# A change to a kernel

A Trainium2 kernel in raw Bass. Each change is traced through the code before it is run; then its result is given, and at the end why.

## The inputs

From the reference program:

~~~python
kernel_name = 'mk_conv_preact_d4_conv_nhwc256_r4_08f536'
~~~

The reference program's inputs, by name, type and shape:

~~~text
x: float32 [8, 16, 16, 64]
L0_conv_weight: float32 [144, 16, 16]
L0_conv_bias: float32 [16, 16]
L0_conv_gamma: float32 [16]
L0_conv_beta: float32 [16]
L0_conv_alpha: float32 [1]
L1_conv_Wq: float32 [64, 64]
L1_conv_Wk: float32 [64, 64]
L1_conv_Wv: float32 [64, 64]
L1_conv_w_lr: float32 [64]
L1_conv_w_forget: float32 [64]
L1_conv_w_eta: float32 [64]
L1_conv_w1_0: float32 [64, 128]
L1_conv_w2_0: float32 [128, 64]
L1_conv_w1_1: float32 [64, 128]
L1_conv_w2_1: float32 [128, 64]
L2_conv_W_qkv: float32 [192, 64]
L3_conv_in_w: float32 [64, 192]
L3_conv_in_b: float32 [192]
L3_conv_out_w: float32 [64, 64]
L3_conv_out_b: float32 [64]
L3_conv_gamma: float32 [64]
L3_conv_beta: float32 [64]
~~~

## The kernel

This version passes the check below. Parts that the changes do not touch are left out, as marked.

~~~python
from contextlib import ExitStack
import numpy as np
import concourse.bass as bass
from concourse import mybir
F32 = mybir.dt.float32
BF16 = mybir.dt.bfloat16
ALU = mybir.AluOpType
ACT = mybir.ActivationFunctionType
AX_X = mybir.AxisListType.X
B, H, W, C = 8, 16, 16, 64
BH, J = 2, 4
HW = H * W
POS = J * HW
NT = 2 * POS
P = 128
E1 = 128
NS = H
TOK = B * W
NK = 9
PADW = H + 6
NHD = 8
BANK = 512
GEPS = 1e-5
GC = 0.044715
GS = float(np.sqrt(2.0 / np.pi))
EXP_PARTS = ((0, 4), (4, NK))
NORM_BANK = (7, 7, 5)
UP_BANKS = ((0, 1, 3, 7), (0, 1, 2, 3))
POOL_SET = {"zero": 1, "inv512": 2, "xpad": 3, "bd": 5, "kv": 7, "scan": 11}
MOMENTUM = ((0, BANK // 2), (0, 0), (2, BANK // 2), (2, 0))
GRAD_SCALE = 2.0 / (W * C)
MAX_LR = 0.1
CONST_COLS = {}
def _const_layout():
    at = 0
    for name, width in (("ident", P), ("pair_half", P), ("sum16", P), ("ones64", P), ("dup64", P),
                        ("center", C), ("center_t", P), ("half_sel", 2 * P), ("tok_sel", J * P), ("gate_scale", 2),
                        ("eps", 1), ("head_sum", 2 * 32)):
        CONST_COLS[name] = (at, at + width)
        at += width
    return at
NCONST = _const_layout()
PARAM_COLS = {}
def _param_layout():
    at = 0
    for name, width in (("conv_bias", 2), ("conv_gamma", 2), ("conv_beta", 2), ("conv_alpha", 1), ("wk", P), ("wv", P),
                        ("wq", P), ("gates", 6), ("mats_e", 3 * C), ("w1_0", E1), ("attn_q", P),
                        ("attn_k", P), ("attn_v", P), ("scan_w", 3 * P), ("scan_b", 3), ("out_w", P), ("out_b", 1),
                        ("ln_gamma", 1), ("ln_beta", 1)):
        PARAM_COLS[name] = (at, at + width)
        at += width
    return at
NPARAM = _param_layout()
def conv_attn_scan_kernel(nc, xs_d, band_d, const_d, param_d, out_d):
    ctx = ExitStack()
    with ctx:
        def sb(name, shape):
            return ctx.enter_context(nc.sbuf_tensor(name, shape, F32))
        sems = {}
        def sem(name):
            if name not in sems:
                sems[name] = ctx.enter_context(nc.semaphore(name))
            return sems[name]
        ps = ctx.enter_context(nc.psum_tensor("ps", [P, 8, BANK], F32))
# ... lines 65 to 67 left out
        def cst(name, rows=P):
            a, b = CONST_COLS[name]
            return const[0:rows, a:b]
        def par(name):
            a, b = PARAM_COLS[name]
            return param[:, a:b]
        ident = cst("ident")
        def carve(arena):
            at = [0]
            def take(*dims):
                n = int(np.prod(dims))
                flat = arena[:, at[0]:at[0] + n]
                at[0] += n
                if len(dims) == 1:
                    return flat
                names = "abc"[:len(dims)]
                return flat.rearrange(f"p ({' '.join(names)}) -> p {' '.join(names)}", **dict(zip(names, dims)))
            return take
# ... lines 86 to 121 left out
        keep_e = sb("keep_e", [P, NS * 8])
# ... lines 123 to 125 left out
        we = mem_cols(3, 8 * C)
        w10 = mem_cols(J * E1)
        wd = mem_cols(3, J * E1)
        qe = mem_cols(3, 8 * C)
        q10 = mem_cols(J * E1)
# ... lines 131 to 136 left out
        zero_bf = zero[:, 0:BANK // 2].bitcast(BF16)
# ... lines 138 to 170 left out
        def momentum(m, pairs=slice(0, 2)):
            bank, col = MOMENTUM[m]
            return ps[:, bank + pairs.start:bank + pairs.stop, col:col + BANK // 2]
        def two_banks(buf):
            return buf.rearrange("p (b n) -> p b n", b=2)
        th1 = ps[:, 4, P:2 * P]
        def acc_half(i):
            return slice(i * POS // 2, (i + 1) * POS // 2)
        ROW = W * (H + 1)
# ... lines 180 to 201 left out
        NWC = 4
        def seq_w(buf, lo, hi):
            return buf[:, :].rearrange("p (b w s) -> p b s w", w=W, s=H + 1)[:, lo:hi, 1:H + 1, :]
        def seq_b(buf, n):
            return buf[:, :].rearrange("p (w h s) -> p s h w", w=W, h=H)[:, 1 + 2 * n:3 + 2 * n]
        def seqs_b(buf, wc):
            n = W // NWC * H * (B + 1)
            return buf[:, wc * n:(wc + 1) * n]
        def bhw(ap, n=B):
            return ap.rearrange("p (b h w) -> p b h w", b=n, h=H)
        def shifted(buf, n):
            dy, dx = 3 * (n // 3), 3 * (n % 3)
            return buf[:, :, dy:dy + H, dx:dx + W]
        block = ctx.enter_context(nc.Block())
        @block.sync
        def _(sp):
            sp.dma_start(xs[:, :, :], xs_d).then_inc(sem("x_in"), 16)
            sp.dma_start(const[:, :], const_d).then_inc(sem("const_in"), 16)
            sp.dma_start(band[:, :], band_d).then_inc(sem("band_in"), 16)
            sp.dma_start(param[:, :], param_d).then_inc(sem("param_in"), 16)
            for q, half_ready in enumerate(("xo_ready", "xo_last")):
                sp.wait_ge(sem(half_ready), 1)
                sp.dma_start(out_d[:, q, :, :], xo[:, q, :, :]).then_inc(sem("out_done"), 16)
            sp.wait_ge(sem("out_done"), 32)
        @block.gpsimd
        def _(pool):
            pool.memset(zero[:, :], 0.0).then_inc(sem("pool_set"), 1)
            pool.memset(inv512[:, :], 1.0 / 512.0).then_inc(sem("pool_set"), 1)
            pool.memset(xpad[:, :, :, :], 0.0).then_inc(sem("pool_set"), 1)
            pool.memset(k_all[:, :], 0.0).then_inc(sem("pool_set"), 1)
            pool.memset(v_neg[:, :], 0.0).then_inc(sem("pool_set"), 1)
            pool.memset(kpad[:, :, :, :], 0.0).then_inc(sem("pool_set"), 1)
            pool.memset(vpad[:, :, :, :], 0.0).then_inc(sem("pool_set"), 1)
            pool.wait_ge(sem("const_in"), 16)
            pool.sem_inc(sem("pool_past"), 1)
            with pool.Fori(0, NS) as t:
                def kept_part(m, new):
                    pool.wait_ge(sem(new), t + 1)
                    pool.sem_inc(sem("pool_past"), 1)
                    pool.tensor_tensor(qe[:, m, :].rearrange("p (b d) -> p b d", b=8),
                                       we[:, m, :].rearrange("p (b d) -> p b d", b=8),
                                       keep_e[:, bass.ts(t, 8)].unsqueeze(2).broadcast_to([P, 8, C]),
                                       ALU.mult).then_inc(sem("kept_" + new), 1)
                def slope_factor(i, squared, ready, done):
                    pool.wait_ge(sem(squared), t + 1)
                    pool.sem_inc(sem("pool_past"), 1)
                    pool.tensor_scalar(z_e[:, i, :], z_sq[:, i, :], 6.0 * GC * GS, 2.0 * GS, ALU.mult, ALU.add).then_inc(sem("pool_link"), 1)
                    pool.wait_ge(sem(ready), t + 1)
                    pool.wait_ge(sem("pool_link"), 5 * t + 3 * i + 1)
                    pool.tensor_tensor(z_f[:, i, :], z_e[:, i, :], act_u[:, i, :], ALU.mult).then_inc(sem("pool_link"), 1)
                    pool.wait_ge(sem("pool_link"), 5 * t + 3 * i + 2)
                    pool.sem_inc(sem("pool_past"), 1)
                    pool.tensor_scalar(z_g[:, i, :], z_f[:, i, :], -1.0, None, ALU.add).then_inc(sem(done), 1)
                kept_part(1, "w11_new")
                pool.wait_ge(sem("w10_new"), 2 * t + 2)
                pool.sem_inc(sem("pool_past"), 1)
                pool.tensor_tensor(q10[:, :].rearrange("p (j e) -> p j e", j=J), w10[:, :].rearrange("p (j e) -> p j e", j=J),
                                   keep_d[:, bass.ts(t, J)].unsqueeze(2).broadcast_to([P, J, E1]),
                                   ALU.mult).then_inc(sem("kept_w10_new"), 1)
                slope_factor(0, "z0_sq", "u0_ready", "factor0")
                pool.wait_ge(sem("tanh0"), t + 1)
# ... lines 263 to 271 left out
            def separators(buf, length):
                pool.memset(buf[:, :].rearrange("p (n s) -> p n s", s=length + 1)[:, :, 0], 0.0).then_inc(sem("pool_set"), 1)
# ... lines 274 to 286 left out
            def scan_input(n):
                pool.wait_ge(sem("silu"), n + 1)
                pool.wait_ge(sem("lam_ready"), 2 * n + 2)
                pool.tensor_tensor(seq_w(inp, 2 * n, 2 * n + 2), bhw(rest)[:, 2 * n:2 * n + 2], bhw(silu)[:, 2 * n:2 * n + 2],
                                   ALU.mult).then_inc(sem("inp_ready"), 1)
            def both_along_h(n):
                cols = slice(2 * n * ROW, 2 * (n + 1) * ROW)
                pool.wait_ge(sem("scan_w"), n + 1)
                pool.tensor_tensor(sw[:, cols], sw[:, cols], rw[:, cols], ALU.add).then_inc(sem("pool_sum"), 1)
# ... lines 296 to 307 left out
        def _(act):
            act.preload_act_table_set("sqrt_and_others")
            act.wait_ge(sem("x_in"), 16)
            act.activation(sq[:, :, :], xs[:, :, :], ACT.Square).then_inc(sem("sq0"), 1)
            act.wait_ge(sem("const_in"), 16)
            act.wait_ge(sem("gvar0"), 1)
            act.activation(gst[:, 3, :], gst[:, 2, :], ACT.Sqrt, bias=cst("eps")).then_inc(sem("gstd0"), 1)
# ... lines 315 to 332 left out
            act.wait_ge(sem("kq_done"), 1)
            act.activation(sq[:, :, :], ps[:, 2:4, :], ACT.Square).then_inc(sem("kq_sq"), 1)
            act.preload_act_table_set("sqrt_and_others")
            act.activation(kraw[:, :], psf[:, 2 * BANK:4 * BANK], ACT.Copy).then_inc(sem("kraw"), 1)
            act.wait_ge(sem("kq_sum"), 1)
            act.activation(k_inv[:, :], ps[:, 0, 0:2 * J * BH], ACT.Sqrt).then_inc(sem("kq_norm"), 1)
            act.wait_ge(sem("kq_done"), 2)
            act.activation(sq[:, :, :], ps[:, 4:6, :], ACT.Square).then_inc(sem("kq_sq"), 1)
            act.wait_ge(sem("pool_set"), POOL_SET["bd"])
            act.wait_ge(sem("v_done"), 1)
            for b2 in range(BH):
                act.activation(v_neg[:, :].rearrange("p (t j g w) -> p g t j w", t=NS, j=J, g=BH)[64 * b2:64 * b2 + 64, b2],
                               psf[64 * b2:64 * b2 + 64, 6 * BANK:8 * BANK].rearrange("p (j t w) -> p t j w", j=J, t=NS),
                               ACT.Copy, scale=-1.0).then_inc(sem("v_ready"), 1)
            act.activation(qraw[:, :], psf[:, 4 * BANK:6 * BANK], ACT.Copy).then_inc(sem("qraw"), 1)
            act.wait_ge(sem("kq_sum"), 2)
            act.activation(q_inv[:, :], ps[:, 0, 2 * J * BH:4 * J * BH], ACT.Sqrt).then_inc(sem("kq_norm"), 1)
            act.preload_act_table_set("gelu_apprx_tanh_and_others")
            act.wait_ge(sem("kbd_ready"), 1)
            act.activation(k_now[:, :], k_all[:, 0:P], ACT.Copy).then_inc(sem("k_now"), 1)
            with act.Fori(0, NS) as t:
                def hidden(i, done, ready, squared):
                    act.wait_ge(sem(done), t + 1)
                    act.activation(act_u[:, i, :], ps[:, 4, P * i:P * i + P], ACT.Gelu_apprx_tanh).then_inc(sem(ready), 1)
                    act.activation(z_sq[:, i, :], ps[:, 4, P * i:P * i + P], ACT.Square).then_inc(sem(squared), 1)
                def tanh(i, out, y, th):
                    act.wait_ge(sem(y), t + 1)
                    act.activation(out, z_y[:, i, :], ACT.Tanh, scale=GS * GC).then_inc(sem(th), 1)
                def turned(m, tp, cp, scale=1.0):
                    act.wait_ge(sem(tp), t + 1)
                    act.activation(wd[:, m, :], ps[:, 6, :], ACT.Copy, scale=scale).then_inc(sem(cp), 1)
                def evicted(out, bank, col, done, ready):
                    act.wait_ge(sem(done), t + 1)
                    act.activation(out, ps[:, bank, col:col + P], ACT.Copy).then_inc(sem(ready), 1)
# ... lines 367 to 403 left out
            def spread_heads(n, slot):
                if n >= 2:
                    act.wait_ge(sem("att_tp"), n - 1)
                act.activation(attx[n % 2][:, :].rearrange("p (h d) -> p h d", d=C // NHD),
                               psf[:, 6 * BANK + slot * P:6 * BANK + (slot + 1) * P].unsqueeze(2).broadcast_to([P, P, C // NHD]),
                               ACT.Copy).then_inc(sem("attx_ready"), 1)
# ... lines 410 to 438 left out
            def root(q):
                act.wait_ge(sem("yvar"), 2 * q + 2)
                act.activation(yv[:, q * B:(q + 1) * B], yv[:, q * B:(q + 1) * B], ACT.Sqrt, scale=1.0 / C, bias=cst("eps"))\
                   .then_inc(sem("ystd"), 1)
# ... lines 443 to 450 left out
        def _(dve):
            linked = [0]
            def link(ins):
                linked[0] += 1
                ins.then_inc(sem("dve_link"), 1)
                dve.wait_ge(sem("dve_link"), linked[0])
# ... lines 457 to 461 left out
            def group_cols(row):
                return gst[:, row, :].rearrange("p (b g) -> p b g", b=B).unsqueeze(3).broadcast_to([P, B, C // 2, 2])
            def inner(q):
                return xpad[:, q, :, 1:C + 1].rearrange("p b (g k) -> p b g k", k=2)
            dve.wait_ge(sem("pool_set"), POOL_SET["xpad"])
            def less_mean(q):
                return dve.tensor_tensor(inner(q), xs[:, q, :].rearrange("p (b g k) -> p b g k", b=B, k=2), group_cols(0), ALU.subtract)
# ... lines 469 to 502 left out
            def group_norm(n):
                for j in (2, 3, 0, 1) if n == 2 else range(J):
                    if n == 2 and j == 0:
                        dve.wait_ge(sem("x3_ready"), 1)
                    src = xc
                    if n == 0:
                        if j == 0:
                            dve.wait_ge(sem("x1_tp"), 1)
                        if j == 2:
                            dve.wait_ge(sem("x1_ready"), 1)
                        src = psf[:, 2 * BANK:4 * BANK]
                    dve.bn_stats(nst[:, j, :], src[:, j * HW:(j + 1) * HW]).then_inc(sem("bn_part"), 1)
                if n == 0:
                    dve.wait_ge(sem("x1_ready"), 2)
                dve.wait_ge(sem("bn_part"), J * (n + 1))
                for j in range(J):
                    last = dve.bn_aggr(nmv[:, j, :], nst[:, j, :])
                link(last)
                link(dve.tensor_tensor(nsm[:, 4, :], nmv[:, :, 0], nmv[:, :, 0], ALU.mult))
                dve.tensor_copy(nsm[:, 6, :], nmv[:, :, 0])
                dve.tensor_tensor(nsm[:, 7, :], nsm[:, 4, :], nmv[:, :, 1], ALU.add).then_inc(sem("npart"), 1)
                dve.wait_ge(sem("ngroup"), n + 1)
                link(dve.tensor_copy(nsm[:, 0:2, :], ps[:, NORM_BANK[n], 0:2 * J].rearrange("p (s j) -> p s j", s=2)))
                link(dve.tensor_tensor(nsm[:, 3, :], nsm[:, 0, :], nsm[:, 0, :], ALU.mult))
                dve.tensor_tensor(nsm[:, 1, :], nsm[:, 1, :], nsm[:, 3, :], ALU.subtract).then_inc(sem("nvar"), 1)
                dve.wait_ge(sem("nstd"), n + 1)
                link(dve.reciprocal(nsm[:, 5, :], nsm[:, 2, :]))
                for j in range(J):
                    dve.tensor_scalar(xn[:, j * HW:(j + 1) * HW], xc[:, j * HW:(j + 1) * HW], nsm[:, 0, j:j + 1],
                                      nsm[:, 5, j:j + 1], ALU.subtract, ALU.mult).then_inc(sem("xn_ready"), 1)
            group_norm(0)
            for m, new in ((1, "w11_new"), (0, "w20_new"), (2, "w21_new")):
                dve.tensor_copy(qe[:, m, :].rearrange("p (b d) -> p b d", b=8),
                                par("mats_e")[:, m * C:(m + 1) * C].unsqueeze(1).broadcast_to([P, 8, C])).then_inc(sem("kept_" + new), 1)
            dve.tensor_copy(q10[:, :].rearrange("p (j e) -> p j e", j=J), par("w1_0").unsqueeze(1).broadcast_to([P, J, E1]))\
               .then_inc(sem("kept_w10_new"), 1)
            dve.wait_ge(sem("gate_sig"), 1)
            link(dve.tensor_reduce(gsum[:, :], gates[:, :].rearrange("p (n w) -> p n w", w=W), AX_X, ALU.add))
            dve.tensor_scalar(vals[:, :], gsum[:, :], cst("gate_scale", 6)[:, 0:1], cst("gate_scale", 6)[:, 1:2], ALU.mult, ALU.add)\
               .then_inc(sem("vals"), 1)
            dve.wait_ge(sem("kq_norm"), 1)
            link(dve.tensor_scalar(k_inv[:, :], k_inv[:, :], 1e-12, None, ALU.max))
            link(dve.reciprocal(k_inv[:, :], k_inv[:, :]))
            dve.tensor_copy(nrm[:, :].rearrange("p (n c) -> p n c", c=C),
                            k_inv[:, :].unsqueeze(2).broadcast_to([P, 2 * J * BH, C])).then_inc(sem("k_spread"), 1)
            dve.wait_ge(sem("pool_set"), POOL_SET["bd"])
            dve.wait_ge(sem("kraw"), 1)
            dve.wait_ge(sem("inv_tp"), 1)
            for b2 in range(BH):
                s = slice(64 * b2, 64 * b2 + 64)
                last = dve.tensor_tensor(kbd[:, :].rearrange("p (t j g w) -> p g t j w", t=NS, j=J, g=BH)[s, b2],
                                         kraw[s, :].rearrange("p (j t w) -> p t j w", j=J, t=NS),
                                         psf[s, 2 * BANK:4 * BANK].rearrange("p (j t w) -> p t j w", j=J, t=NS), ALU.mult)
            last.then_inc(sem("kbd_ready"), 1)
            dve.wait_ge(sem("coef_ps"), 1)
            for i, buf in ((0, eta_e), (1, keep_e)):
                dve.tensor_copy(buf[:, :].rearrange("p (t j g) -> p g j t", t=NS, j=J),
                                ps[:, 1, 128 * i:128 * i + 128].rearrange("p (g j t) -> p g j t", g=BH, j=J))
            for i, buf in ((0, eta_d), (1, keep_d)):
                dve.tensor_copy(buf[:, :].rearrange("p (t j) -> p j t", t=NS),
                                ps[:, 1, 256 + 64 * i:320 + 64 * i].rearrange("p (j t) -> p j t", j=J))
            dve.tensor_copy(lrn[:, :], ps[:, 1, 384:384 + NS]).then_inc(sem("coef_ready"), 1)
            dve.wait_ge(sem("kq_norm"), 2)
            link(dve.tensor_scalar(q_inv[:, :], q_inv[:, :], 1e-12, None, ALU.max))
            link(dve.reciprocal(q_inv[:, :], q_inv[:, :]))
            dve.tensor_copy(hf[:, :].rearrange("p (n c) -> p n c", c=C),
                            q_inv[:, :].unsqueeze(2).broadcast_to([P, 2 * J * BH, C])).then_inc(sem("q_spread"), 1)
            dve.wait_ge(sem("coef_ready"), 1)
            for grad in ("g10", "g21", "g11", "g20"):
                dve.wait_ge(sem(grad), 1)
            def updated(m, new, grad, count):
                dve.wait_ge(sem(grad), count)
                dve.wait_ge(sem("kept_" + new), count)
                dve.tensor_tensor(two_banks(we[:, m, :]), momentum(m), two_banks(qe[:, m, :]), ALU.add).then_inc(sem(new), 1)
            def updated_w10(half, count):
                dve.wait_ge(sem("g10"), count)
                dve.wait_ge(sem("kept_w10_new"), count)
                cols = slice(half * BANK // 2, (half + 1) * BANK // 2)
                dve.tensor_tensor(w10[:, cols], momentum(3, slice(half, half + 1)), q10[:, cols], ALU.add).then_inc(sem("w10_new"), 1)
            with dve.Fori(0, NS) as t:
                def mom_scale(m):
                    v = momentum(m)
                    if m < 3:
                        v = v.rearrange("p b (i d) -> p b i d", d=C)
                        eta = eta_e[:, bass.ts(t, 8)].rearrange("p (b i) -> p b i", b=2).unsqueeze(3).broadcast_to([P, 2, 4, C])
                    else:
                        v = v.rearrange("p b (i e) -> p b i e", e=E1)
                        eta = eta_d[:, bass.ts(t, J)].rearrange("p (b i) -> p b i", b=2).unsqueeze(3).broadcast_to([P, 2, 2, E1])
                    dve.tensor_tensor(v, v, eta, ALU.mult).then_inc(sem("scaled"), 1)
                def arg(i, squared, y):
                    dve.wait_ge(sem(squared), t + 1)
                    dve.scalar_tensor_tensor(z_y[:, i, :], z_sq[:, i, :], 1.0 / GC, ps[:, 4, P * i:P * i + P], ALU.add, ALU.mult)\
                       .then_inc(sem(y), 1)
                updated_w10(0, t + 1)
                updated_w10(1, t + 1)
                updated(1, "w11_new", "g20", t + 1)
                updated(0, "w20_new", "g20", t + 1)
                arg(0, "z0_sq", "y0")
                updated(2, "w21_new", "g21", t + 1)
                mom_scale(1)
                mom_scale(2)
                arg(1, "z1_sq", "y1")
                mom_scale(3)
# ... lines 606 to 610 left out
                dve.scalar_tensor_tensor(dz1[:, :], z_p[:, 1, :], -2.0, ps[:, 5, 2 * P:3 * P], ALU.add, ALU.mult).then_inc(sem("dz1_ready"), 1)
                mom_scale(0)
                dve.wait_ge(sem("tok_raw"), t + 1)
                dve.wait_ge(sem("du0_done"), t + 1)
                dve.scalar_tensor_tensor(dz0_tok[:, :], tok_raw[:, 2, :], -2.0, ps[:, 5, 3 * P:4 * P], ALU.add, ALU.mult)\
                   .then_inc(sem("dz0_ready"), 1)
            updated_w10(0, NS + 1)
            updated_w10(1, NS + 1)
            updated(1, "w11_new", "g20", NS + 1)
            updated(0, "w20_new", "g20", NS + 1)
            updated(2, "w21_new", "g21", NS + 1)
            dve.wait_ge(sem("qraw"), 1)
            dve.wait_ge(sem("inv_tp"), 2)
            dve.tensor_tensor(qt[:, :], qraw[:, :], psf[:, 4 * BANK:6 * BANK], ALU.mult).then_inc(sem("qt_ready"), 1)
            dve.wait_ge(sem("w11_new"), NS + 1)
            dve.wait_ge(sem("w20_new"), NS + 1)
            link(dve.tensor_reduce(wms[:, 0:2, :], we[:, 0:2, :].rearrange("p m (b d) -> p m d b", b=8), AX_X, ALU.add))
            dve.tensor_scalar(w11s[:, :, :], wms[:, 1, :].unsqueeze(1).broadcast_to([P, 2, C]), 1.0 / B, None, ALU.mult)
# ... lines 629 to 638 left out
            group_norm(1)
            dve.tensor_scalar(wout[0:C, :], par("out_w")[0:C, 0:C], par("ln_gamma")[0:C], None, ALU.mult).then_inc(sem("wout"), 1)
            dve.wait_ge(sem("pool_set"), POOL_SET["kv"] - 1)
            dve.wait_ge(sem("aqkv_done"), 1)
# ... lines 643 to 645 left out
            def gate_chunk(wc):
                n = W // NWC
                dve.wait_ge(sem("og_ready"), 4)
                dve.wait_ge(sem("sum_done"), wc + 1)
                dve.tensor_tensor(bhw(tot)[:, :, :, wc * n:(wc + 1) * n],
                                  ps[:, 4 + wc, :].rearrange("p (b w h) -> p b h w", b=B, w=n),
                                  bhw(og[:, :])[:, :, :, wc * n:(wc + 1) * n], ALU.mult).then_inc(sem("tot_ready"), 1)
# ... lines 653 to 659 left out
            for first, end in EXP_PARTS:
                dve.tensor_tensor(att[:, first:end, :], scores[:, first:end, :],
                                  mx[:, :].unsqueeze(1).broadcast_to([P, end - first, P]), ALU.subtract).then_inc(sem("sub_ready"), 1)
            dve.wait_ge(sem("av_ready"), 1)
            def att_cols_of(n):
                return psf[:, n % 3 * 2 * BANK:(n % 3 + 1) * 2 * BANK]
            def times_v(n):
                dve.wait_ge(sem("att_tp"), n + 1)
                if n >= 5 and n % 2:
                    dve.wait_ge(sem("odd_sum"), n // 2 - 1)
                if n >= 6 and n % 2 == 0:
                    dve.wait_ge(sem("even_sum"), n // 2 - 2)
                out = prod[1 + n // 2 % 2] if n % 2 else acc if n == 2 else prod[3] if n else prod[0]
                dve.tensor_tensor(bhw(out, J), bhw(att_cols_of(n), J), shifted(vpad, n), ALU.mult).then_inc(sem("pv_ready"), 1)
            def add_even(n):
                dve.wait_ge(sem("pv_ready"), n + 1)
                if n > 4:
                    dve.wait_ge(sem("even_sum"), n // 2 - 2)
                dve.tensor_tensor(acc[:, :], acc[:, :], prod[3], ALU.add).then_inc(sem("even_sum"), 1)
# ... lines 679 to 702 left out
            dve.tensor_tensor(xrow[:, :, :, :].rearrange("p q j (g c) -> p (q j g) c", c=C),
                              psf[:, 6 * BANK:8 * BANK].rearrange("p (n c) -> p n c", c=C),
                              bout[:, :].unsqueeze(1).broadcast_to([P, 16, C]), ALU.add).then_inc(sem("xrow_ready"), 1)
            def silu_chunk(n):
                cols = slice(n * BANK, (n + 1) * BANK)
                dve.wait_ge(sem("sig_ready"), n + 1)
                dve.scalar_tensor_tensor(silu[:, cols], ps[:, 4 + n, :], par("scan_b")[:, 1:2], sig_i[:, cols], ALU.add, ALU.mult)\
                   .then_inc(sem("silu"), 1)
            def scan_along_h(n):
                rows = slice(2 * n * ROW, 2 * (n + 1) * ROW)
                dve.wait_ge(sem("lam_ready"), 2 * n + 1)
                dve.wait_ge(sem("inp_ready"), n + 1)
                dve.tensor_tensor_scan(sw[:, rows], lam[:, rows], inp[:, rows], 0.0, ALU.mult, ALU.add)
                dve.tensor_tensor_scan(rw[:, rows][:, ::-1], lam[:, rows][:, ::-1], inp[:, rows][:, ::-1], 0.0, ALU.mult, ALU.add)\
                   .then_inc(sem("scan_w"), 1)
# ... lines 718 to 745 left out
            dve.tensor_tensor(xo[:, 1], xo[:, 1], xrow[:, 1], ALU.add).then_inc(sem("xo_last"), 1)
        @block.tensor
        def _(pe):
            def keep_warm(bank, n):
                for _ in range(n):
                    pe.matmul(ps[:, bank, :], zero_bf[:, 0:P], zero_bf[:, :], start=True, stop=True)
            pe.wait_ge(sem("pool_set"), POOL_SET["zero"])
            keep_warm(0, 7)
            pe.wait_ge(sem("pool_set"), POOL_SET["inv512"])
            pe.wait_ge(sem("x_in"), 16)
            for q in range(2):
                pe.matmul(ps[:, 0, :], inv512[:, :], xs[:, q, :], start=(q == 0), stop=(q == 1))
            pe.wait_ge(sem("sq0"), 1)
# ... lines 759 to 762 left out
            pe.wait_ge(sem("band_in"), 16)
            pe.wait_ge(sem("const_in"), 16)
            for m in range(2):
                for q in range(2):
# ... lines 767 to 784 left out
            def norm_group(n):
                pe.wait_ge(sem("npart"), n + 1)
                pe.matmul(ps[:, NORM_BANK[n], 0:2 * J], cst("pair_half"), nsm[:, 6:8, :].rearrange("p s j -> p (s j)"), start=True, stop=True)\
                  .then_inc(sem("ngroup"), 1)
# ... lines 789 to 791 left out
            def normalised(n, half):
                pe.wait_ge(sem("xn_ready"), n * J + (half + 1) * J // 2)
            def project(bank, w, src, norm=None):
                for n in range(2):
                    if norm is not None:
                        normalised(norm, n)
                    mm = pe.matmul(ps[:, bank + n, :], w, src[:, n * BANK:(n + 1) * BANK], start=True, stop=True)
                return mm
            for n in range(2):
                normalised(0, n)
                mm = pe.matmul(ps[0:6, n, :], par("gates"), xn[:, n * BANK:(n + 1) * BANK], start=True, stop=True)
            mm.then_inc(sem("gate_done"), 1)
            project(2, par("wk"), xn).then_inc(sem("kq_done"), 1)
            project(4, par("wq"), xn).then_inc(sem("kq_done"), 1)
            pe.wait_ge(sem("gate_sig"), 1)
            def square_sums(col):
                for i in range(2 * J):
                    mm = pe.matmul(ps[:, 0, col + BH * i:col + BH * i + BH], sq[:, i // J, (i % J) * P:(i % J + 1) * P],
                                   cst("ones64")[:, 0:P:64], start=True, stop=True)
                return mm
            def turn_all(at, src):
                for i in range(2 * J):
                    mm = pe.transpose(psf[:, at * BANK + i * P:at * BANK + (i + 1) * P], src[:, i * P:(i + 1) * P], ident)
                return mm
            pe.wait_ge(sem("kq_sq"), 1)
            square_sums(0).then_inc(sem("kq_sum"), 1)
            project(6, par("wv"), xn).then_inc(sem("v_done"), 1)
            pe.wait_ge(sem("kraw"), 1)
            pe.wait_ge(sem("k_spread"), 1)
            turn_all(2, nrm).then_inc(sem("inv_tp"), 1)
            keep_warm(1, 4)
            pe.wait_ge(sem("vals"), 1)
            for i, gate in ((0, 2), (1, 1)):
                for b2 in range(BH):
                    r = 3 * b2 + gate
                    pe.matmul(ps[:, 1, 128 * i + 64 * b2:128 * i + 64 * b2 + 64], const[0:6, r:r + 1].broadcast_to([6, P]),
                              vals[:, :], start=True, stop=True)
                pe.matmul(ps[:, 1, 256 + 64 * i:320 + 64 * i], cst("half_sel", 6)[:, i * P:(i + 1) * P], vals[:, :], start=True, stop=True)
            for j in range(J):
                mm = pe.matmul(ps[:, 1, 384:384 + NS], cst("tok_sel", 6)[:, j * P:(j + 1) * P], vals[:, j * NS:(j + 1) * NS],
                               start=(j == 0), stop=(j == J - 1))
            mm.then_inc(sem("coef_ps"), 1)
            pe.wait_ge(sem("kq_sq"), 2)
            pe.wait_ge(sem("kq_norm"), 1)
            square_sums(2 * J * BH).then_inc(sem("kq_sum"), 1)
            pe.wait_ge(sem("v_ready"), 2)
            keep_warm(6, 2)
            pe.wait_ge(sem("kbd_ready"), 1)
            for bank, grad in ((2, "g10"), (3, "g21"), (0, "g11"), (1, "g20")):
                if bank == 0:
                    pe.wait_ge(sem("kq_norm"), 2)
                    pe.wait_ge(sem("coef_ready"), 1)
                pe.matmul(ps[:, bank, :], zero_bf[:, 0:P], zero_bf[:, :], start=True, stop=True).then_inc(sem(grad), 1)
            pe.wait_ge(sem("v_ready"), 2)
            pe.wait_ge(sem("qraw"), 1)
            pe.wait_ge(sem("pool_set"), POOL_SET["bd"])
            with pe.Fori(0, NS) as t:
                def by_halves(bank, col, w, x, pairs=range(J)):
                    for j in pairs:
                        for h in range(2):
                            mm = pe.matmul(ps[64 * h:64 * h + 64, bank, col + 32 * j:col + 32 * j + 32],
                                           w[:, P * j + 64 * h:P * j + 64 * h + 64], x[:, 32 * j:32 * j + 32], start=True, stop=True)
                    return mm
                def by_image(bank, col, w, x):
                    for j in range(J):
                        for g in range(BH):
                            n = 32 * j + W * g
                            mm = pe.matmul(ps[64 * g:64 * g + 64, bank, col + n:col + n + W], w[:, P * j + 64 * g:P * j + 64 * g + 64],
                                           x[:, n:n + W], start=False, stop=True, skip_group_check=True)
                    return mm
                def begin(bank, col, x):
                    pe.matmul(ps[:, bank, col:col + P], ident, x, start=True, stop=False, skip_group_check=True)
                def turn(bank, col, x):
                    return pe.transpose(ps[:, bank, col:col + P], x, ident)
                def turn_weights(m):
                    for j in range(J):
                        mm = turn(6, P * j, we[:, m, P * j:P * j + P])
                    return mm
                def gradient(m, j, left, right):
                    bank, col = MOMENTUM[m]
                    col += P * (j % 2)
                    return pe.matmul(ps[:, bank + j // 2, col:col + P], left[32 * j:32 * j + 32, :], right[32 * j:32 * j + 32, :],
                                     start=False, stop=False, skip_group_check=True)
                pe.wait_ge(sem("k_now"), t + 1)
                pe.wait_ge(sem("w10_new"), 2 * t + 1)
                by_halves(4, 0, w10, k_now, (0, 1))
                pe.wait_ge(sem("w10_new"), 2 * t + 2)
                by_halves(4, 0, w10, k_now, (2, 3)).then_inc(sem("z0_done"), 1)
                pe.wait_ge(sem("w11_new"), t + 1)
                turn_weights(1).then_inc(sem("w11_tp"), 1)
                begin(5, 0, k_now[:, :])
                turn(7, 3 * P, k_now[:, :])
                pe.wait_ge(sem("w20_new"), t + 1)
                pe.wait_ge(sem("u0_ready"), t + 1)
                by_image(5, 0, we[:, 0, :], act_u[:, 0, :]).then_inc(sem("h1_ps"), 1)
                turn(7, 0, act_u[:, 0, :])
                pe.wait_ge(sem("w11_d"), t + 1)
                pe.wait_ge(sem("w21_new"), t + 1)
                turn_weights(2).then_inc(sem("w21_tp"), 1)
                pe.wait_ge(sem("y0"), t + 1)
                pe.wait_ge(sem("h1_ready"), t + 1)
                by_halves(4, P, wd[:, 1, :], h1bd).then_inc(sem("z1_done"), 1)
                turn(7, P, h1bd[:, :])
                begin(5, P, v_neg[:, bass.ts(t, P)])
                pe.matmul(ps[:, 5, P:2 * P], ident, h1bd[:, :], start=False, stop=False, skip_group_check=True)
                pe.wait_ge(sem("u1_ready"), t + 1)
                by_image(5, P, we[:, 2, :], act_u[:, 1, :]).then_inc(sem("h2_ps"), 1)
                pe.wait_ge(sem("w21_d"), t + 1)
                turn_weights(0).then_inc(sem("w20_tp"), 1)
                pe.wait_ge(sem("r_ready"), t + 1)
                by_halves(5, 2 * P, wd[:, 2, :], rbd).then_inc(sem("du1_done"), 1)
                turn(7, 2 * P, rbd[:, :]).then_inc(sem("lr_tp"), 1)
                pe.wait_ge(sem("slope1"), t + 1)
                begin(4, 3 * P, rbd[:, :])
                pe.wait_ge(sem("dz1_ready"), t + 1)
                by_image(4, 3 * P, we[:, 1, :], dz1).then_inc(sem("dh1_ps"), 1)
                pe.wait_ge(sem("tok_lr"), t + 1)
                turn(7, 0, act_u[:, 1, :])
                turn(7, P, dz1[:, :])
                pe.wait_ge(sem("slope0"), t + 1)
                turn(7, 2 * P, z_p[:, 0, :]).then_inc(sem("raw_tp"), 1)
                pe.wait_ge(sem("w20_d"), t + 1)
                pe.wait_ge(sem("dh1_ready"), t + 1)
                for j in range(J):
                    mm = pe.matmul(ps[32 * j:32 * j + 32, 5, 3 * P:4 * P], dhbd[:, 32 * j:32 * j + 32], wd[:, 0, P * j:P * j + P],
                                   start=True, stop=True)
                mm.then_inc(sem("du0_done"), 1)
                turn(6, 0, dhbd[:, :]).then_inc(sem("dh1_tp"), 1)
                u0_lr, h1_lr, r_lr, k_lr = (tok_lr[:, i, :] for i in range(4))
                u1_raw, dz1_raw = tok_raw[:, 0, :], tok_raw[:, 1, :]
                pe.wait_ge(sem("tok_raw"), t + 1)
                pe.wait_ge(sem("scaled"), 4 * t + 4)
                gradient(1, 0, dz1_raw, h1_lr)
                gradient(1, 2, dz1_raw, h1_lr)
                gradient(2, 1, u1_raw, r_lr)
                gradient(2, 3, u1_raw, r_lr).then_inc(sem("pe_round"), 1)
                pe.wait_ge(sem("pe_round"), 2 * t + 1)
                gradient(1, 1, dz1_raw, h1_lr)
                gradient(1, 3, dz1_raw, h1_lr).then_inc(sem("g11"), 1)
                gradient(2, 0, u1_raw, r_lr)
                gradient(2, 2, u1_raw, r_lr).then_inc(sem("g21"), 1)
                pe.wait_ge(sem("dz0_ready"), t + 1)
                pe.wait_ge(sem("dh_tok"), t + 1)
                gradient(3, 0, k_lr, dz0_tok)
                gradient(3, 2, k_lr, dz0_tok)
                gradient(0, 1, u0_lr, dh_tok)
                gradient(0, 3, u0_lr, dh_tok).then_inc(sem("pe_round"), 1)
                pe.wait_ge(sem("pe_round"), 2 * t + 2)
                gradient(3, 1, k_lr, dz0_tok)
                gradient(3, 3, k_lr, dz0_tok).then_inc(sem("g10"), 1)
                gradient(0, 0, u0_lr, dh_tok)
                gradient(0, 2, u0_lr, dh_tok).then_inc(sem("g20"), 1)
            pe.wait_ge(sem("w10_new"), 2 * NS + 2)
            for j in range(J):
                mm = pe.matmul(ps[:, 6, 0:E1], cst("dup64"), w10[:, j * E1:(j + 1) * E1], start=(j == 0), stop=(j == J - 1))
# ... lines 947 to 951 left out
            def up(w, src, i):
                for n in range(4):
                    bh, half = n // 2, n % 2
                    if i:
                        pe.wait_ge(sem("uf_ready"), 4 * i)
                    pe.matmul(ps[:, UP_BANKS[i][n], :], w[64 * bh:64 * bh + 64, :], src[64 * bh:64 * bh + 64, half * BANK:(half + 1) * BANK],
                              start=True, stop=True).then_inc(sem("zf_done"), 1)
            def down(w, bank, i):
                for n in range(4):
                    bh, half = n // 2, n % 2
                    pe.wait_ge(sem("uf_ready"), 4 * i + n + 1)
                    mm = pe.matmul(ps[64 * bh:64 * bh + 64, bank + half, :], w, uf[:, n * BANK:(n + 1) * BANK], start=True, stop=True)
                mm.then_inc(sem("hf_done"), 1)
            pe.wait_ge(sem("w11_new"), NS + 1)
            pe.wait_ge(sem("w20_new"), NS + 1)
            pe.wait_ge(sem("w21_new"), NS + 1)
            up(w10m, qt, 0)
            pe.wait_ge(sem("wm_sum"), 1)
            pe.transpose(ps[:, 6, 0:E1], w11s[:, :, :].rearrange("p g d -> p (g d)"), ident).then_inc(sem("wm_tp"), 1)
            down(wme[:, 0, :], 4, 0)
            pe.wait_ge(sem("wm_sum"), 2)
# ... lines 973 to 979 left out
            keep_warm(0, 5)
            project(2, par("attn_k"), xn, 1).then_inc(sem("aqkv_done"), 1)
            project(0, par("attn_q"), xn).then_inc(sem("aqkv_done"), 1)
            project(4, par("attn_v"), xn).then_inc(sem("aqkv_done"), 1)
            for n in range(NK):
                if n == NK - 1:
# ... lines 986 to 993 left out
            def turn_probs(slot, src):
                return pe.transpose(psf[:, 6 * BANK + slot * P:6 * BANK + (slot + 1) * P], src, ident)
# ... lines 996 to 1024 left out
            keep_warm(0, 5)
            def feature(f, n, bank):
                bh, half = n // 2, n % 2
                pe.matmul(ps[:, bank, :], par("scan_w")[64 * bh:64 * bh + 64, f * P:(f + 1) * P],
                          xn[64 * bh:64 * bh + 64, half * BANK:(half + 1) * BANK], start=True, stop=True).then_inc(sem("feat_done"), 1)
            for n in range(4):
                if n < 2:
# ... lines 1032 to 1072 left out
    def put(name, value):
        a, b = CONST_COLS[name]
        v = np.asarray(value, np.float32).reshape(-1, b - a)
        c[:v.shape[0], a:b] = v
# ... lines 1077 to 1103 left out
def _block_diag(m):
    out = np.zeros((2 * m.shape[0], 2 * m.shape[1]), np.float32)
    out[:m.shape[0], :m.shape[1]] = m
    out[m.shape[0]:, m.shape[1]:] = m
    return out
def kernel(x, L0_conv_weight, L0_conv_bias, L0_conv_gamma, L0_conv_beta, L0_conv_alpha, L1_conv_Wq, L1_conv_Wk, L1_conv_Wv,
# ... lines 1110 to 1121 left out
    def put(name, value):
        a, b = PARAM_COLS[name]
        blk[:, a:b] = np.asarray(value).reshape(P, b - a)
    def rows16(v):
        return np.repeat(np.asarray(v).reshape(2, 8), 16, axis=1).T
    def twice(m):
        return np.concatenate([np.asarray(m)] * 2, axis=0)
# ... lines 1129 to 1152 left out
    args = [nc.dram_tensor(n, a.shape, F32, kind="ExternalInput").ap() for n, a in arrays.items()]
    out = nc.dram_tensor("out", (P, 2, J, P), F32, kind="ExternalOutput").ap()
# ... lines 1155 to 1159 left out
~~~

## The check

Each version is built for the chip and then run in the instruction-level simulator with its race detector on. The run must end, and the outputs must be finite and agree with the reference within bounds. A version can fail by a data race, a semaphore race, a deadlock, NaN or inf, wrong values, a read of memory that it has not written, or a refusal by the build. The simulator fills memory that was never written with NaN and refuses most reads of bytes that still belong to an earlier tile.

## Change 1, to the kernel above

~~~diff
--- before.py
+++ after.py
@@ -532,10 +532,12 @@
                                       nsm[:, 5, j:j + 1], ALU.subtract, ALU.mult).then_inc(sem("xn_ready"), 1)
             group_norm(0)
             for m, new in ((1, "w11_new"), (0, "w20_new"), (2, "w21_new")):
-                dve.tensor_copy(qe[:, m, :].rearrange("p (b d) -> p b d", b=8),
-                                par("mats_e")[:, m * C:(m + 1) * C].unsqueeze(1).broadcast_to([P, 8, C])).then_inc(sem("kept_" + new), 1)
-            dve.tensor_copy(q10[:, :].rearrange("p (j e) -> p j e", j=J), par("w1_0").unsqueeze(1).broadcast_to([P, J, E1]))\
-               .then_inc(sem("kept_w10_new"), 1)
+                w_or_kept = qe if m == 2 else we
+                dve.tensor_copy(w_or_kept[:, m, :].rearrange("p (b d) -> p b d", b=8),
+                                par("mats_e")[:, m * C:(m + 1) * C].unsqueeze(1).broadcast_to([P, 8, C]))\
+                   .then_inc(sem("kept_" + new if m == 2 else new), 1)
+            dve.tensor_copy(w10[:, :].rearrange("p (j e) -> p j e", j=J), par("w1_0").unsqueeze(1).broadcast_to([P, J, E1]))\
+               .then_inc(sem("w10_new"), 2)
             dve.wait_ge(sem("gate_sig"), 1)
             link(dve.tensor_reduce(gsum[:, :], gates[:, :].rearrange("p (n w) -> p n w", w=W), AX_X, ALU.add))
             dve.tensor_scalar(vals[:, :], gsum[:, :], cst("gate_scale", 6)[:, 0:1], cst("gate_scale", 6)[:, 1:2], ALU.mult, ALU.add)\
@@ -568,7 +570,7 @@
             dve.tensor_copy(hf[:, :].rearrange("p (n c) -> p n c", c=C),
                             q_inv[:, :].unsqueeze(2).broadcast_to([P, 2 * J * BH, C])).then_inc(sem("q_spread"), 1)
             dve.wait_ge(sem("coef_ready"), 1)
-            for grad in ("g10", "g21", "g11", "g20"):
+            for grad in ("g21", "m_zero"):
                 dve.wait_ge(sem(grad), 1)
             def updated(m, new, grad, count):
                 dve.wait_ge(sem(grad), count)
@@ -593,10 +595,6 @@
                     dve.wait_ge(sem(squared), t + 1)
                     dve.scalar_tensor_tensor(z_y[:, i, :], z_sq[:, i, :], 1.0 / GC, ps[:, 4, P * i:P * i + P], ALU.add, ALU.mult)\
                        .then_inc(sem(y), 1)
-                updated_w10(0, t + 1)
-                updated_w10(1, t + 1)
-                updated(1, "w11_new", "g20", t + 1)
-                updated(0, "w20_new", "g20", t + 1)
                 arg(0, "z0_sq", "y0")
                 updated(2, "w21_new", "g21", t + 1)
                 mom_scale(1)
@@ -614,10 +612,10 @@
                 dve.wait_ge(sem("du0_done"), t + 1)
                 dve.scalar_tensor_tensor(dz0_tok[:, :], tok_raw[:, 2, :], -2.0, ps[:, 5, 3 * P:4 * P], ALU.add, ALU.mult)\
                    .then_inc(sem("dz0_ready"), 1)
-            updated_w10(0, NS + 1)
-            updated_w10(1, NS + 1)
-            updated(1, "w11_new", "g20", NS + 1)
-            updated(0, "w20_new", "g20", NS + 1)
+                updated_w10(0, t + 1)
+                updated_w10(1, t + 1)
+                updated(1, "w11_new", "g20", t + 1)
+                updated(0, "w20_new", "g20", t + 1)
             updated(2, "w21_new", "g21", NS + 1)
             dve.wait_ge(sem("qraw"), 1)
             dve.wait_ge(sem("inv_tp"), 2)
@@ -749,6 +747,9 @@
             def keep_warm(bank, n):
                 for _ in range(n):
                     pe.matmul(ps[:, bank, :], zero_bf[:, 0:P], zero_bf[:, :], start=True, stop=True)
+            def fill(bank, col, n, times=1):
+                for _ in range(times):
+                    pe.matmul(ps[:, bank, col:col + n], zero_bf[:, 0:P], zero_bf[:, 0:n], start=True, stop=True, skip_group_check=True)
             pe.wait_ge(sem("pool_set"), POOL_SET["zero"])
             keep_warm(0, 7)
             pe.wait_ge(sem("pool_set"), POOL_SET["inv512"])
@@ -804,8 +805,8 @@
             project(2, par("wk"), xn).then_inc(sem("kq_done"), 1)
             project(4, par("wq"), xn).then_inc(sem("kq_done"), 1)
             pe.wait_ge(sem("gate_sig"), 1)
-            def square_sums(col):
-                for i in range(2 * J):
+            def square_sums(col, rows=range(2 * J)):
+                for i in rows:
                     mm = pe.matmul(ps[:, 0, col + BH * i:col + BH * i + BH], sq[:, i // J, (i % J) * P:(i % J + 1) * P],
                                    cst("ones64")[:, 0:P:64], start=True, stop=True)
                 return mm
@@ -819,7 +820,12 @@
             pe.wait_ge(sem("kraw"), 1)
             pe.wait_ge(sem("k_spread"), 1)
             turn_all(2, nrm).then_inc(sem("inv_tp"), 1)
-            keep_warm(1, 4)
+            pe.wait_ge(sem("kq_sq"), 2)
+            pe.wait_ge(sem("kq_norm"), 1)
+            for part in range(4):
+                fill(0, 64, BANK - 64)
+                mm = square_sums(2 * J * BH, range(2 * part, 2 * part + 2))
+            mm.then_inc(sem("kq_sum"), 1)
             pe.wait_ge(sem("vals"), 1)
             for i, gate in ((0, 2), (1, 1)):
                 for b2 in range(BH):
@@ -831,19 +837,18 @@
                 mm = pe.matmul(ps[:, 1, 384:384 + NS], cst("tok_sel", 6)[:, j * P:(j + 1) * P], vals[:, j * NS:(j + 1) * NS],
                                start=(j == 0), stop=(j == J - 1))
             mm.then_inc(sem("coef_ps"), 1)
-            pe.wait_ge(sem("kq_sq"), 2)
-            pe.wait_ge(sem("kq_norm"), 1)
-            square_sums(2 * J * BH).then_inc(sem("kq_sum"), 1)
-            pe.wait_ge(sem("v_ready"), 2)
-            keep_warm(6, 2)
-            pe.wait_ge(sem("kbd_ready"), 1)
-            for bank, grad in ((2, "g10"), (3, "g21"), (0, "g11"), (1, "g20")):
-                if bank == 0:
-                    pe.wait_ge(sem("kq_norm"), 2)
-                    pe.wait_ge(sem("coef_ready"), 1)
-                pe.matmul(ps[:, bank, :], zero_bf[:, 0:P], zero_bf[:, :], start=True, stop=True).then_inc(sem(grad), 1)
             pe.wait_ge(sem("v_ready"), 2)
             pe.wait_ge(sem("qraw"), 1)
+            keep_warm(6, 3)
+            pe.wait_ge(sem("kbd_ready"), 1)
+            for bank in (2, 3):
+                mm = pe.matmul(ps[:, bank, :], zero_bf[:, 0:P], zero_bf[:, :], start=True, stop=True)
+            mm.then_inc(sem("g21"), 1)
+            pe.wait_ge(sem("kq_norm"), 2)
+            pe.wait_ge(sem("coef_ready"), 1)
+            for bank in (0, 1):
+                mm = pe.matmul(ps[:, bank, :], zero_bf[:, 0:P], zero_bf[:, :], start=True, stop=True)
+            mm.then_inc(sem("m_zero"), 1)
             pe.wait_ge(sem("pool_set"), POOL_SET["bd"])
             with pe.Fori(0, NS) as t:
                 def by_halves(bank, col, w, x, pairs=range(J)):
@@ -872,15 +877,18 @@
                     col += P * (j % 2)
                     return pe.matmul(ps[:, bank + j // 2, col:col + P], left[32 * j:32 * j + 32, :], right[32 * j:32 * j + 32, :],
                                      start=False, stop=False, skip_group_check=True)
+                fill(7, 0, BANK, 2)
                 pe.wait_ge(sem("k_now"), t + 1)
                 pe.wait_ge(sem("w10_new"), 2 * t + 1)
                 by_halves(4, 0, w10, k_now, (0, 1))
                 pe.wait_ge(sem("w10_new"), 2 * t + 2)
                 by_halves(4, 0, w10, k_now, (2, 3)).then_inc(sem("z0_done"), 1)
+                fill(7, 0, BANK)
                 pe.wait_ge(sem("w11_new"), t + 1)
                 turn_weights(1).then_inc(sem("w11_tp"), 1)
                 begin(5, 0, k_now[:, :])
                 turn(7, 3 * P, k_now[:, :])
+                fill(7, 0, 2 * P)
                 pe.wait_ge(sem("w20_new"), t + 1)
                 pe.wait_ge(sem("u0_ready"), t + 1)
                 by_image(5, 0, we[:, 0, :], act_u[:, 0, :]).then_inc(sem("h1_ps"), 1)
@@ -894,6 +902,7 @@
                 turn(7, P, h1bd[:, :])
                 begin(5, P, v_neg[:, bass.ts(t, P)])
                 pe.matmul(ps[:, 5, P:2 * P], ident, h1bd[:, :], start=False, stop=False, skip_group_check=True)
+                fill(7, 2 * P, P, 2)
                 pe.wait_ge(sem("u1_ready"), t + 1)
                 by_image(5, P, we[:, 2, :], act_u[:, 1, :]).then_inc(sem("h2_ps"), 1)
                 pe.wait_ge(sem("w21_d"), t + 1)
@@ -903,6 +912,7 @@
                 turn(7, 2 * P, rbd[:, :]).then_inc(sem("lr_tp"), 1)
                 pe.wait_ge(sem("slope1"), t + 1)
                 begin(4, 3 * P, rbd[:, :])
+                fill(4, 2 * P, P, 3)
                 pe.wait_ge(sem("dz1_ready"), t + 1)
                 by_image(4, 3 * P, we[:, 1, :], dz1).then_inc(sem("dh1_ps"), 1)
                 pe.wait_ge(sem("tok_lr"), t + 1)
@@ -911,6 +921,7 @@
                 pe.wait_ge(sem("slope0"), t + 1)
                 turn(7, 2 * P, z_p[:, 0, :]).then_inc(sem("raw_tp"), 1)
                 pe.wait_ge(sem("w20_d"), t + 1)
+                fill(6, P, 3 * P)
                 pe.wait_ge(sem("dh1_ready"), t + 1)
                 for j in range(J):
                     mm = pe.matmul(ps[32 * j:32 * j + 32, 5, 3 * P:4 * P], dhbd[:, 32 * j:32 * j + 32], wd[:, 0, P * j:P * j + P],
@@ -925,6 +936,7 @@
                 gradient(1, 2, dz1_raw, h1_lr)
                 gradient(2, 1, u1_raw, r_lr)
                 gradient(2, 3, u1_raw, r_lr).then_inc(sem("pe_round"), 1)
+                fill(7, 0, 2 * P)
                 pe.wait_ge(sem("pe_round"), 2 * t + 1)
                 gradient(1, 1, dz1_raw, h1_lr)
                 gradient(1, 3, dz1_raw, h1_lr).then_inc(sem("g11"), 1)
@@ -936,6 +948,7 @@
                 gradient(3, 2, k_lr, dz0_tok)
                 gradient(0, 1, u0_lr, dh_tok)
                 gradient(0, 3, u0_lr, dh_tok).then_inc(sem("pe_round"), 1)
+                fill(7, 0, 2 * P)
                 pe.wait_ge(sem("pe_round"), 2 * t + 2)
                 gradient(3, 1, k_lr, dz0_tok)
                 gradient(3, 3, k_lr, dz0_tok).then_inc(sem("g10"), 1)
~~~

### Trace

1. The diff, hunk by hunk.
 - DVE start values: m = 1 and m = 0 go into `we` with increments of `w11_new` and `w20_new`. m = 2 stays in `qe` with `kept_w21_new`. `w10` is written in place of `q10`, with `w10_new` raised by 2.
 - DVE before the loop: waits `g21` and `m_zero` at 1, no longer `g10`, `g11`, `g20`.
 - DVE loop head: four updates removed. DVE loop tail: the same four with count t + 1. After the loop only `updated(2, ...)` stays.
 - PE: new helper `fill`, and `square_sums` takes `rows`.
 - PE: `keep_warm(1, 4)` goes. The second square sums (bank 0, columns 16 to 31) move before `vals`, with fills of bank 0 columns 64 to 511.
 - PE: the zeroing of banks 2, 3 raises `g21` once, and that of banks 0, 1 raises `m_zero`. `keep_warm(6, 3)` comes after `qraw`.
 - PE loop: fills in bank 7, bank 4 columns 256 to 383, and bank 6 columns 128 to 511.

2. Counts of `w10_new`. The start copy gives 2. Trip 0 on PE waits for 1 and 2. The tail of trip 0 makes 4, and trip 1 waits for 3 and 4. After trip 15 the value is 34, and PE waits `2 * NS + 2` = 34. A middle trip, t = 7, waits for 16, which is 2 plus seven tails of 2. The counts agree. The Trainium skill's overview says compute semaphores increment by 1. Whether an increment of 2 is refused is not shown by any line, so it remains a small open risk.

3. Counts of `w11_new` and `w20_new`: 1 at the start, t + 2 after the tail of trip t, 17 at the end. The later waits for `NS + 1` = 17 are met. The Pool's `kept_w11_new` reaches t + 1 in trip t, and the tail asks t + 1. `kept_w10_new` does the same. For `g10` and `g20` the initial increment is gone, PE gives t + 1 in trip t, and the tail asks t + 1. `g21` and `kept_w21_new` keep their initial 1 and meet t + 1 at trips 0, 7 and 15, and 17 after the loop. No deadlock follows from these. A wait on `g11` in the omitted lines would be off by one, but none is printed.

4. Do the tail updates overwrite weights still in use? PE reads `w10` before `z0_done`, and `we[:, 0]` in `turn_weights(0)`. Both precede the accumulations that raise `g10` and `g20`, and matmuls complete in order. Pool reads are covered by `dve.wait_ge(sem("kept_" + new), count)`. This closes.

5. Does the DVE touch momentum banks while PE writes them? `momentum(3)` is banks 2 and 3. After `g10` the remaining gradients are `gradient(0, 0)` and `gradient(0, 2)` in banks 0 and 1. The updates of banks 0 and 1 wait for `g20`. In trip 0, `updated(2)` reads banks 2 and 3 behind `g21` = 1, and `mom_scale(1)` has `m_zero`. Closed.

6. New early square sums: `sq` is complete at `kq_sq` 2, and bank 0 is last read by ACT for `k_inv`, covered by `kq_norm` 1. ACT reads the new sums only after `kq_sum` 2. The fills start at column 64, away from columns 0 to 31, and come before the last increment. Each start clears written-bits only, and the sums are single matmuls that do not accumulate. The gate matmuls' bank 0 result has been read by `gate_sig`. Closed.

7. Fills in the loop. `fill(7, 0, BANK, 2)` at the head of trip t overwrites transposes of trip t − 1. Their readers are omitted, but PE had waited `tok_raw` and `dh_tok` before its last gradients, so those reads look finished. The fill at bank 4 columns 256 to 383 starts after `begin(4, 3 * P, ...)`, whose result `by_image` accumulates at columns 384 to 511. As the PSUM page of the Trainium skill states, a starting matmul clears the written-bits of the whole bank for the quadrants it touches. Question: does `by_image` then overwrite the identity term instead of adding? `fill` has `start=True`, covers all 128 partitions, and lies in the same 2 KiB bank 4. The following `by_image(4, 3 * P, we[:, 1, :], dz1)` has `start=False`, so it finds the bits clear and overwrites. The term `rbd` is therefore lost from dh1. This is a definite wrong-value fault.

8. The same question for the other accumulating groups: `begin(5, 0, ...)` and `begin(5, P, ...)` are in bank 5, while the neighbouring fills are in bank 7. The momentum banks 0 to 3 get no fill in the loop. Only the bank 4 case of step 7 is hit.

9. Who orders the Pool's reads? In the old code `w11_new` first rose in `updated(1, ...)`, after the DVE had written `keep_e` and passed `coef_ready`. Now it rises at the start copy. The Pool's printed path is `pool.wait_ge(sem("const_in"), 16)`, a `sem_inc`, then `kept_part(1, "w11_new")`, whose wait in trip 0 is for 1. It then reads `keep_e[:, bass.ts(t, 8)]`. No wait on `coef_ready` stands between, and no line is omitted there.

10. When is `keep_e` written? By the DVE copy from `ps[:, 1, ...]`, after `vals`, `kbd_ready` and `coef_ps`, all later in DVE order than the start copy that released the Pool. The Pool's read and the DVE's write are joined by nothing. The following Pool read of `keep_d`, behind `w10_new` at 2, is free in the same way. The Pool can reach both long before the writes, so in the simulator the bytes may also be the unwritten NaN fill. `keep_e` is its own SBUF tensor from `sb("keep_e", ...)`, so no earlier content stands in.

11. Weighing. Steps 9 and 10 give an unordered read and write in SBUF in the first trip, present on every schedule, met before the loop work of PE begins. The lost `rbd` term of step 7 would surface only in final values. The same fault could also be seen as unwritten or NaN data, but with the race detector on, the missing order between Pool read and DVE write is the likeliest first report. The forecast is a data race on `keep_e`.

Verdict before the run: it fails with a data race (chance of passing: 4 in 100).

### Result

The version read memory that it had not written, or went out of bounds.

~~~text
RuntimeError: Attempt to read data for sbuf tensor keep_e (id: 37) accessed memory that's uninitialized
~~~

## Trying a fix

Steps 9 and 10 found it: the uninitialized tensor `keep_e` is what the Pool's first `kept_part(1, "w11_new")` reads, released by the start copy. A Pool wait for `coef_ready` at 1 before its loop covers `keep_e` and `keep_d`. Step 7's bank 4 fill is moved before its `begin`.

~~~diff
--- before.py
+++ after.py
@@ -235,4 +235,5 @@
             pool.wait_ge(sem("const_in"), 16)
             pool.sem_inc(sem("pool_past"), 1)
+            pool.wait_ge(sem("coef_ready"), 1)
             with pool.Fori(0, NS) as t:
                 def kept_part(m, new):
@@ -912,6 +913,6 @@
                 turn(7, 2 * P, rbd[:, :]).then_inc(sem("lr_tp"), 1)
                 pe.wait_ge(sem("slope1"), t + 1)
+                fill(4, 2 * P, P, 3)
                 begin(4, 3 * P, rbd[:, :])
-                fill(4, 2 * P, P, 3)
                 pe.wait_ge(sem("dz1_ready"), t + 1)
                 by_image(4, 3 * P, we[:, 1, :], dz1).then_inc(sem("dh1_ps"), 1)
~~~

`coef_ready` rises on the last of the DVE copies that fill `keep_e`, `keep_d` and `lrn`, so the Pool reads written data. The DVE needs only Pool memsets before that point, so no cycle is printed. With the fill first, `begin` sets the bits that `by_image` adds onto. What remains is early writes of `we` and `w10`, whose arena may be shared in left-out lines, and left-out readers of bank 7. Chance of passing: 70 in 100.

The patched version passed the check.

The run confirms that ordering the Pool behind `coef_ready` ends the unwritten read, and that the increment of 2 passes. The patch cures the fault and keeps change 1's early start copies. The run does not show that the bank 4 swap was needed. The patched version was not run on a chip.

## Why change 1 failed

The deciding rule comes from the Trainium skill's overview: engines are unsynchronized, so only a semaphore orders the Pool behind the DVE. Before the change `updated(1, "w11_new", ...)` stood after `dve.wait_ge(sem("coef_ready"), 1)`, so the Pool's wait for `w11_new` also carried the coefficients. A chip can be harmed too: nothing holds the Pool back until the copies land, so it can multiply by leftover SBUF bytes. That is not run.

The trace in hindsight. Steps 9 and 10 found the real cause. Step 11 went wrong in ranking a data race first, on the assumption that the detector reports the missing order before the read fails. Step 10 had already said "The Pool can reach both long before the writes". The check lists a read of unwritten memory as a failure of its own, and that read comes before the DVE has written `keep_e`.

Step 7 called the lost `rbd` term "a definite wrong-value fault". No run shows a wrong value from it: the failing run stopped earlier, and the patched version moves the fill before `begin`. By step 7's rule the term is lost on a chip, though that was not run. The swap is sound by that rule, whatever the simulator makes of the other order.

The counts hold: `w10_new` ends at 2 + 2 · 16 = 34, `w11_new` at 17. Step 2's open risk, the increment of 2, did not stop the build or the simulator.

To carry over. When a change raises a semaphore earlier, list every wait on it in other engines and ask which other buffers that wait also protected. If the consumer then runs before a buffer's first write, the unwritten read can be reported before a race.
